# A change to a kernel

A Trainium2 kernel in raw Bass. Each change is traced through the code before it is run; then its result is given, and at the end why.

## The inputs

The reference program's inputs, by name, type and shape:

~~~text
x: float32 [16, 256, 256]
ctx_1024: float32 [16, 77, 256]
L0_xattn_Wq: float32 [256, 256]
L0_xattn_bq: float32 [256]
L0_xattn_Wk: float32 [256, 256]
L0_xattn_bk: float32 [256]
L0_xattn_Wv: float32 [256, 256]
L0_xattn_bv: float32 [256]
L0_xattn_Wo: float32 [256, 256]
L0_xattn_bo: float32 [256]
L0_ffn_gate_w: float32 [8, 256]
L0_ffn_lb_bias: float32 [8]
L0_ffn_w1: float32 [8, 256, 256]
L0_ffn_w2: float32 [8, 256, 256]
L0_ffn_cfc: float32 [256, 256]
L0_ffn_cproj: float32 [256, 256]
~~~

## The kernel

This version passes the check below. Parts that the changes do not touch are left out, as marked.

~~~python
from contextlib import ExitStack
import concourse.bass as bass
import numpy as np
from concourse import mybir
F32 = mybir.dt.float32
BF16 = mybir.dt.bfloat16
I32 = mybir.dt.int32
U32 = mybir.dt.uint32
ALU = mybir.AluOpType
ACT = mybir.ActivationFunctionType
AX = mybir.AxisListType
P = 128
NK = 77
NH = 16
DH = 16
D = 256
KC = D // P
T = 2
TOK = T * P
E = 8
SW = 80
ROUNDS = 4
SPARE = 18
BANK = 512
SB = 3
ORDER = (8, 0, 1, 2, 3, 4, 5, 6, 7)
EXPERTS = E + 1
LN_EPS = 1e-5
class Signal:
    def __init__(self, sem, per):
        self.sem, self.per = sem, per
    def at(self, b, k=None):
        k = self.per if k is None else max(k, 0)
        value = (b + 1) * self.per + k
        return max(value, 0) if isinstance(value, int) else value
def xattn_moe_kernel(nc, x, ctx_in, wq, wk, wv, wo, bq, bk, bv, bo, gate_w, lb_bias, w1, w2, cfc, cproj,
                     ident_in, head_of_in, iota_in, keep_in, inv_k_in, out):
    NB = x.shape[0]
    sw_dram = nc.dram_tensor("sw_scratch", [E, TOK], F32, kind="Internal").ap()
    with ExitStack() as stack:
        def sb(name, shape, dt=F32):
            return stack.enter_context(nc.sbuf_tensor(name, shape, dt))
        def ps(name, shape):
            return stack.enter_context(nc.psum_tensor(name, shape, F32))
        signals = []
        def sig(name, per=1):
            signals.append(Signal(stack.enter_context(nc.semaphore(name)), per))
            return signals[-1]
        def plain(name):
            return stack.enter_context(nc.semaphore(name))
        wq_sb, wk_sb, wv_sb, wo_sb = (sb(n, [P, KC, D]) for n in ("wq_sb", "wk_sb", "wv_sb", "wo_sb"))
        w1_sb = sb("w1_sb", [P, E + 1, KC, D])
        w2_sb = sb("w2_sb", [P, E + 1, KC, D])
        gate_sb = sb("gate_sb", [P, KC, E])
        bq_sb, bk_sb = sb("bq_sb", [P, KC]), sb("bk_sb", [P, KC])
        bv_sb = sb("bv_sb", [NK, D])
        bo_sb = sb("bo_sb", [P, D])
        lb_sb = sb("lb_sb", [P, E])
        ident = sb("ident", [P, P])
        head_of = sb("head_of", [P, 8])
        iota = sb("iota", [P, E])
        keep = sb("keep", [P, NH * 8])
        inv_k = sb("inv_k", [P, NH * 8])
        ones = sb("ones", [P, 1])
        half_pow, neg_half_pow = sb("half_pow", [P, T * E]), sb("neg_half_pow", [P, T])
        x_sb = sb("x_sb", [P, 2, T, D])
        ctx_sb = sb("ctx_sb", [NK, D])
        ctxT = sb("ctxT", [P, KC, NK])
        kT = sb("kT", [P, KC, NK])
        k_diag = sb("k_diag", [P, KC, 8, NK])
        v_pad = sb("v_pad", [NK, 2, NH, 2 * DH])
        ln_stats, ln_mv, ln_rstd = sb("ln_stats", [P, T, 6]), sb("ln_mv", [P, T, 2]), sb("ln_rstd", [P, T])
        ln_veps, ln_minus, ln_shift = (sb(f"ln_{n}", [P, T]) for n in ("veps", "minus", "shift"))
        xn = sb("xn", [P, T, D])
        xnT = sb("xnT", [P, KC, TOK])
        qT = sb("qT", [P, KC, TOK])
        S = sb("S", [P, 2, T, NH, NK])
        top8 = sb("top8", [P, T, NH, 8])
        csum = sb("csum", [P, T, NH * 8])
        bounds = sb("bounds", [P, T, NH * 8])
        tau = sb("tau", [P, 2, T, NH])
        over = sb("over", [P, 2, T, NH, NK])
        attn = sb("attn", [P, T, NH, NK])
        signs = sb("signs", [P, 2, T, NH, SW], BF16)
        fold_a, fold_b = sb("fold_a", [P, T, NH, SW // 2], BF16), sb("fold_b", [P, T * NH, SW // 4], BF16)
        fsum, den = sb("fsum", [P, T * NH]), sb("den", [P, T * NH])
        rden, step = sb("rden", [P, T * NH]), sb("step", [P, T * NH])
        spare_f, spare_n, spare_r = (sb(f"spare_{n}", [P, T * NH]) for n in "fnr")
        tol, asum, unsettled = (sb(n, [P, T * NH]) for n in ("tol", "asum", "unsettled"))
        unsettled_any = sb("unsettled_any", [P, 1])
        unsettled_count = sb("unsettled_count", [1, 1], I32)
        attnT = sb("attnT", [NK, T, NH, P])
        OT = sb("OT", [P, KC, TOK])
        xb = sb("xb", [P, 2, T, D])
        x1 = sb("x1", [P, 2, T, D])
        f_stats, f_mv, f_rstd = sb("f_stats", [P, T, 6]), sb("f_mv", [P, T, 2]), sb("f_rstd", [P, T])
        f_veps, f_minus, f_shift = (sb(f"f_{n}", [P, T]) for n in ("veps", "minus", "shift"))
        x1n = sb("x1n", [P, T, D])
        x1nT = sb("x1nT", [P, 2, KC, TOK])
        biased, best = sb("biased", [P, T, E]), sb("best", [P, T, 8])
        best_at, best_f = sb("best_at", [P, T, 8], U32), sb("best_f", [P, T, 2])
        first, chosen = sb("first", [P, T, E]), sb("chosen", [P, T, E])
        sigm, wsel = sb("sigm", [P, T, E]), sb("wsel", [P, T, E])
        wsum, wrec, wnorm = sb("wsum", [P, T]), sb("wrec", [P, T]), sb("wnorm", [P, T, E])
        sw = sb("sw", [P, T, E])
        swT = sb("swT", [E, TOK])
        sw_all = sb("sw_all", [P, 2, E, TOK])
        g = sb("g", [P, 2, KC, TOK])
        hid = sb("hid", [P, 2, KC, TOK])
        y = sb("y", [P, T, D])
        s_ps = ps("s_ps", [P, SB, BANK])
        h_ps = ps("h_ps", [P, 2, KC, TOK])
        y_ps = ps("y_ps", [P, T, D])
        m_ps = ps("m_ps", [P, 2, BANK])
        w_att, w_ffn, consts, spare_step = (plain(n) for n in ("w_att_loaded", "w_ffn_loaded", "consts_set",
                                                               "spare_step"))
        x_loaded = [plain(f"x_loaded_{p}") for p in range(2)]
        ctx_loaded = sig("ctx_loaded", 16)
        sw_stored, sw_spread, out_stored = sig("sw_stored", 16), sig("sw_spread", 16), sig("out_stored", 16)
        ctxT_done, ctxT_taken = sig("ctxT_done"), sig("ctxT_taken")
        k_done, k_taken = sig("k_done"), sig("k_taken")
        v_done, v_taken = sig("v_done"), sig("v_taken", 2)
        xT_done, xT_taken = sig("xT_done", T), sig("xT_taken", T)
        q_done, q_taken = sig("q_done", KC), sig("q_taken", KC)
        o_done, o_taken = sig("o_done", T), sig("o_taken", T)
        count_done, count_taken = sig("count_done"), sig("count_taken")
        wo_done, x1_done = sig("wo_done", T), sig("x1_done", T)
        x1T_done, x1T_taken = sig("x1T_done", T), sig("x1T_taken", T)
        logits_done, logits_sigm = sig("logits_done"), sig("logits_sigm")
        swT_done, swT_taken = sig("swT_done"), sig("swT_taken")
        k_diag_ready = sig("k_diag_ready")
        s_done, s_taken = sig("s_done", T), sig("s_taken", T)
        veps_ready, rstd_ready, shift_ready = sig("veps_ready", T), sig("rstd_ready"), sig("shift_ready")
        xn_ready = sig("xn_ready", T)
        ln_chain = sig("ln_chain", 2 * T)
        top_chain = sig("top_chain", 3 * T)
        tau_first, tau_ready = sig("tau_first", T), sig("tau_ready", ROUNDS)
        over_ready, relu_done, sign_done = (sig(n, ROUNDS * T) for n in ("over_ready", "relu_done", "sign_done"))
        f_summed, signs_folded = sig("f_summed", ROUNDS * T), sig("signs_folded", ROUNDS * T)
        attn_over, attn_ready, attn_summed = (sig(n, T) for n in ("attn_over", "attn_ready", "attn_summed"))
        newton_chain = sig("newton_chain", 4 * ROUNDS)
        check_chain, unsettled_known, attn_checked = sig("check_chain", 4), sig("unsettled_known"), sig("attn_checked")
        aT_done, aT_taken = sig("aT_done", 4 * T), sig("aT_taken", 4 * T)
        xb_ready = sig("xb_ready")
        f_chain, f_veps_ready = sig("f_chain", 2 * T), sig("f_veps_ready", T)
        f_rstd_ready, f_shift_ready, x1n_ready = sig("f_rstd_ready"), sig("f_shift_ready"), sig("x1n_ready", T)
        gate_chain, w_ready, sw_ready = sig("gate_chain", 10), sig("w_ready"), sig("sw_ready")
        l1_done, gated, hid_ready, l2_done = (sig(n, EXPERTS) for n in ("l1_done", "gated", "hid_ready", "l2_done"))
        y_ready = sig("y_ready", T)
        def x_loads(b):
            return 8 * b + 16
        def rt(r, t):
            return r * T + t + 1
        def row(ap, n):
            return ap.rearrange("(a n) -> a n", a=1).broadcast_to([n, ap.shape[0]])
        def chunked(w):
            return w.rearrange("(k p) n -> p k n", p=P)
        waits_stood = {e: plain(f"waits_stood_{n}") for n, e in
                       (("dve", mybir.EngineType.DVE), ("sp", mybir.EngineType.SP))}
        def stand(eng):
            eng.sem_inc(waits_stood[eng.engine], 1)
        block = stack.enter_context(nc.Block())
        N_ATT_LOADS = 4 + 10
        N_CONSTS = 6
        def turns(eng, turn, first=None):
            if first is not None:
                first()
            turn(0, 0, 1, new=True)
            turn(1, 1, 0, new=True, mid=True)
            turn(2, 0, 1, new=True, mid=True, late=True)
            with eng.Fori(3, NB - 1, 2) as b:
                turn(b, 1, 0, new=True, mid=True, late=True, old=True)
                turn(b + 1, 0, 1, new=True, mid=True, late=True, old=True)
            turn(NB - 1, 1, 0, new=True, mid=True, late=True, old=True, ahead=False)
            turn(NB, 0, 1, mid=True, late=True, old=True)
            turn(NB + 1, 1, 0, late=True, old=True)
            turn(NB + 2, 0, 1, old=True)
        @block.sync
        def _(sp):
            def load_context(b):
                sp.wait_ge(ctxT_done.sem, ctxT_done.at(b - 1))
                stand(sp)
                sp.dma_start(ctx_sb[:], ctx_in[b]).then_inc(ctx_loaded.sem, 16)
            def load_x(b, p):
                sp.wait_ge(xn_ready.sem, xn_ready.at(b - 2))
                stand(sp)
                sp.wait_ge(xb_ready.sem, xb_ready.at(b - 2))
                stand(sp)
                sp.dma_start(x_sb[:, p], x[b].rearrange("(t p) d -> p t d", p=P)).then_inc(x_loaded[p], 16)
            def spread_weights(f, p):
                sp.wait_ge(swT_taken.sem, swT_taken.at(f))
                stand(sp)
                sp.dma_start(sw_dram[:], swT[:]).then_inc(sw_stored.sem, 16)
                sp.wait_ge(sw_stored.sem, sw_stored.at(f))
                stand(sp)
                sp.wait_ge(gated.sem, gated.at(f - 2))
                stand(sp)
                sp.dma_start(sw_all[:, p],
                             sw_dram.rearrange("(a e) n -> a (e n)", a=1).broadcast_to([P, E * TOK])
                             ).then_inc(sw_spread.sem, 16)
            def store(f):
                sp.wait_ge(y_ready.sem, y_ready.at(f))
                stand(sp)
                sp.dma_start(out[f].rearrange("(t p) d -> p t d", p=P), y[:]).then_inc(out_stored.sem, 16)
            def turn(b, p, q, new=False, late=False, old=False):
                if new:
                    load_context(b + 1)
                    load_x(b + 2, p)
                if late:
                    spread_weights(b - 2, p)
                if old:
                    store(b - 3)
            sp.dma_start(ctx_sb[:], ctx_in[0]).then_inc(ctx_loaded.sem, 16)
            sp.dma_start(x_sb[:, 0], x[0].rearrange("(t p) d -> p t d", p=P)).then_inc(x_loaded[0], 16)
            for dst, src in ((wk_sb, wk), (wv_sb, wv), (wq_sb, wq), (wo_sb, wo)):
                sp.dma_start(dst[:], chunked(src)).then_inc(w_att, 16)
            sp.dma_start(x_sb[:, 1], x[1].rearrange("(t p) d -> p t d", p=P)).then_inc(x_loaded[1], 16)
            turn(0, 0, 1, new=True)
            turn(1, 1, 0, new=True)
            turn(2, 0, 1, new=True, late=True)
            with sp.Fori(3, NB - 3, 2) as b:
                turn(b, 1, 0, new=True, late=True, old=True)
                turn(b + 1, 0, 1, new=True, late=True, old=True)
            turn(NB - 3, 1, 0, new=True, late=True, old=True)
            load_context(NB - 1)
            for b in range(NB - 2, NB + 3):
                turn(b, b % 2, 1 - b % 2, late=b < NB + 2, old=True)
            sp.wait_ge(out_stored.sem, out_stored.at(NB - 1))
        @block.gpsimd
        def _(pool):
            for s in signals:
                pool.sem_inc(s.sem, s.per)
            pool.sem_inc(x_loaded[1], 8)
            for t, v in ((ones, 1.0), (half_pow, 0.5), (neg_half_pow, -0.5)):
                pool.memset(t[:], v).then_inc(consts, 1)
            pool.wait_ge(w_att, 16 * N_ATT_LOADS)
            pool.dma_start(w1_sb[:, 0:E], w1.rearrange("e (k p) n -> p e k n", p=P)).then_inc(w_ffn, 16)
            pool.dma_start(w1_sb[:, E], chunked(cfc)).then_inc(w_ffn, 16)
            pool.dma_start(w2_sb[:, 0:E], w2.rearrange("e (k p) n -> p e k n", p=P)).then_inc(w_ffn, 16)
            pool.dma_start(w2_sb[:, E], chunked(cproj)).then_inc(w_ffn, 16)
            pool.dma_start(gate_sb[:], chunked(gate_w)).then_inc(w_ffn, 16)
            pool.wait_ge(consts, N_CONSTS)
            def new_rstd(b):
                pool.wait_ge(veps_ready.sem, veps_ready.at(b))
                pool.wait_ge(xn_ready.sem, xn_ready.at(b - 1))
                pool.tensor_tensor(ln_rstd[:], ln_veps[:], neg_half_pow[:], ALU.pow).then_inc(rstd_ready.sem, 1)
                pool.wait_ge(rstd_ready.sem, rstd_ready.at(b))
                pool.tensor_tensor(ln_shift[:], ln_minus[:], ln_rstd[:], ALU.mult).then_inc(shift_ready.sem, 1)
            def new_keys(b):
                pool.wait_ge(k_taken.sem, k_taken.at(b))
                pool.wait_ge(s_done.sem, s_done.at(b - 1))
                pool.tensor_tensor(k_diag[:],
                                   kT[:].rearrange("p c (o k) -> p c o k", o=1).broadcast_to([P, KC, 8, NK]),
                                   head_of[:].rearrange("p (c h o) -> p c h o", c=1, o=1).broadcast_to([P, KC, 8, NK]),
                                   ALU.mult).then_inc(k_diag_ready.sem, 1)
            def new_residual(b, p):
                pool.wait_ge(x_loaded[p], x_loads(b))
                pool.wait_ge(x1_done.sem, x1_done.at(b - 2))
                pool.tensor_tensor(xb[:, p], x_sb[:, p],
                                   bo_sb[:].rearrange("p (o d) -> p o d", o=1).broadcast_to([P, T, D]),
                                   ALU.add).then_inc(xb_ready.sem, 1)
            def minus_tau(dst, p, t):
                return pool.tensor_tensor(dst, S[:, p, t],
                                          tau[:, p, t].rearrange("p (h o) -> p h o", o=1).broadcast_to([P, NH, NK]),
                                          ALU.subtract)
            def subtract(b, p, r, t):
                if r:
                    pool.wait_ge(tau_ready.sem, tau_ready.at(b, r))
                else:
                    pool.wait_ge(tau_first.sem, tau_first.at(b, t + 1))
                    pool.wait_ge(tau_ready.sem, tau_ready.at(b - 2))
                minus_tau(over[:, p, t], p, t).then_inc(over_ready.sem, 1)
            def mid_subtract(m, p, t):
                pool.wait_ge(tau_ready.sem, tau_ready.at(m))
                pool.wait_ge(aT_done.sem, aT_done.at(m - 1))
                minus_tau(attn[:, t], p, t).then_inc(attn_over.sem, 1)
            def late_rstd(m):
                pool.wait_ge(f_veps_ready.sem, f_veps_ready.at(m))
                pool.wait_ge(x1n_ready.sem, x1n_ready.at(m - 1))
                pool.tensor_tensor(f_rstd[:], f_veps[:], neg_half_pow[:], ALU.pow).then_inc(f_rstd_ready.sem, 1)
                pool.wait_ge(f_rstd_ready.sem, f_rstd_ready.at(m))
                pool.tensor_tensor(f_shift[:], f_minus[:], f_rstd[:], ALU.mult).then_inc(f_shift_ready.sem, 1)
            def late_weight_roots(m):
                pool.wait_ge(w_ready.sem, w_ready.at(m))
                pool.wait_ge(swT_done.sem, swT_done.at(m - 1))
                pool.tensor_tensor(sw[:].rearrange("p t e -> p (t e)"), wnorm[:].rearrange("p t e -> p (t e)"),
                                   half_pow[:], ALU.pow).then_inc(sw_ready.sem, 1)
            def turn(b, p, q, new=False, mid=False, late=False, old=False, ahead=True):
                if new:
                    new_keys(b)
                if mid:
                    for t in range(T):
                        subtract(b - 1, q, 2, t)
                if new and ahead:
                    new_rstd(b + 1)
                if mid:
                    for t in range(T):
                        subtract(b - 1, q, 3, t)
                if new:
                    for t in range(T):
                        subtract(b, p, 0, t)
                if mid:
                    for t in range(T):
                        mid_subtract(b - 1, q, t)
                if late:
                    late_rstd(b - 2)
                if new:
                    new_residual(b, p)
                    for t in range(T):
                        subtract(b, p, 1, t)
                if late:
                    late_weight_roots(b - 2)
            turns(pool, turn, lambda: new_rstd(0))
        @block.scalar
        def _(act):
            for dst, src in ((ident, ident_in), (head_of, head_of_in), (iota, iota_in), (keep, keep_in),
                             (inv_k, inv_k_in), (bq_sb, bq), (bk_sb, bk)):
                act.dma_start(dst[:], src).then_inc(w_att, 16)
            act.dma_start(bv_sb[:], row(bv, NK)).then_inc(w_att, 16)
            act.dma_start(bo_sb[:], row(bo, P)).then_inc(w_att, 16)
            act.dma_start(lb_sb[:], row(lb_bias, P)).then_inc(w_att, 16)
            act.wait_ge(w_att, 16 * N_ATT_LOADS)
            act.activation(sigm[:, 0, :], iota[:], ACT.Sigmoid)
            def pair(bank):
                return m_ps[:, bank, 0:2 * P].rearrange("p (k n) -> p k n", k=2)
            def new_norm(b, p):
                act.wait_ge(shift_ready.sem, shift_ready.at(b))
                act.wait_ge(xT_done.sem, xT_done.at(b - 1))
                for t in range(T):
                    act.activation(xn[:, t], x_sb[:, p, t], ACT.Identity, bias=ln_shift[:, t:t + 1],
                                   scale=ln_rstd[:, t:t + 1]).then_inc(xn_ready.sem, 1)
            def late_norm(m, p):
                act.wait_ge(f_shift_ready.sem, f_shift_ready.at(m))
                act.wait_ge(x1T_done.sem, x1T_done.at(m - 1))
                for t in range(T):
                    act.activation(x1n[:, t], x1[:, p, t], ACT.Identity, bias=f_shift[:, t:t + 1],
                                   scale=f_rstd[:, t:t + 1]).then_inc(x1n_ready.sem, 1)
            def new_context(b):
                act.wait_ge(ctxT_done.sem, ctxT_done.at(b))
                act.wait_ge(v_done.sem, v_done.at(b - 1))
                act.activation(ctxT[:], m_ps[:, 0, 0:KC * NK].rearrange("p (k n) -> p k n", k=KC),
                               ACT.Copy).then_inc(ctxT_taken.sem, 1)
            def new_keys(b):
                act.wait_ge(k_done.sem, k_done.at(b))
                act.wait_ge(k_diag_ready.sem, k_diag_ready.at(b - 1))
                for c in range(KC):
                    last = act.activation(kT[:, c], m_ps[:, 1, c * NK:(c + 1) * NK], ACT.Identity,
                                          bias=bk_sb[:, c:c + 1])
                last.then_inc(k_taken.sem, 1)
            def new_turned(b, t):
                act.wait_ge(q_done.sem, q_done.at(b - 1))
                act.wait_ge(xT_done.sem, xT_done.at(b, t + 1))
                act.activation(xnT[:, :, t * P:(t + 1) * P], pair(t), ACT.Copy).then_inc(xT_taken.sem, 1)
            def new_queries(b):
                act.wait_ge(s_done.sem, s_done.at(b - 1))
                for c in range(KC):
                    act.wait_ge(q_done.sem, q_done.at(b, c + 1))
                    act.activation(qT[:, c], m_ps[:, c, 0:TOK], ACT.Identity, bias=bq_sb[:, c:c + 1]
                                   ).then_inc(q_taken.sem, 1)
            def new_scores(b, p, t):
                act.wait_ge(s_done.sem, s_done.at(b, t + 1))
                act.wait_ge(attn_checked.sem, attn_checked.at(b - 2))
                flat = S[:, p, t].rearrange("p h k -> p (h k)")
                act.activation(flat[:, 0:12 * NK].rearrange("p (a n) -> p a n", a=2), s_ps[:, 0:2, 0:6 * NK],
                               ACT.Copy, scale=DH ** -0.5)
                act.activation(flat[:, 12 * NK:], s_ps[:, 2, 0:4 * NK], ACT.Copy, scale=DH ** -0.5
                               ).then_inc(s_taken.sem, 1)
            def sign_relu(b, p, r, t):
                act.wait_ge(over_ready.sem, over_ready.at(b, rt(r, t)))
                if r:
                    act.wait_ge(signs_folded.sem, signs_folded.at(b, rt(r - 1, t)))
                else:
                    act.wait_ge(signs_folded.sem, signs_folded.at(b - 2))
                act.activation(signs[:, p, t, :, 0:NK], over[:, p, t], ACT.Sign).then_inc(sign_done.sem, 1)
                act.wait_ge(sign_done.sem, sign_done.at(b, rt(r, t)))
                act.activation(over[:, p, t], over[:, p, t], ACT.Relu).then_inc(relu_done.sem, 1)
            def mid_attention(m, t):
                act.wait_ge(attn_over.sem, attn_over.at(m, t + 1))
                act.activation(attn[:, t], attn[:, t], ACT.Relu).then_inc(attn_ready.sem, 1)
            def late_product(m, t):
                for i in range(4):
                    n = 4 * t + i
                    act.wait_ge(aT_done.sem, aT_done.at(m, n + 1))
                    act.wait_ge(o_done.sem, o_done.at(m - 1, t + 1))
                    act.activation(attnT[:, t, 4 * i:4 * i + 4, :],
                                   s_ps[0:NK, n % SB, :].rearrange("p (h n) -> p h n", h=4),
                                   ACT.Copy).then_inc(aT_taken.sem, 1)
                act.wait_ge(o_done.sem, o_done.at(m, t + 1))
                act.wait_ge(wo_done.sem, wo_done.at(m - 1))
                act.activation(OT[:, :, t * P:(t + 1) * P], pair(t), ACT.Copy).then_inc(o_taken.sem, 1)
            def late_turned(m, p):
                act.wait_ge(l1_done.sem, l1_done.at(m - 2))
                for t in range(T):
                    act.wait_ge(x1T_done.sem, x1T_done.at(m, t + 1))
                    act.activation(x1nT[:, p, :, t * P:(t + 1) * P], pair(t), ACT.Copy).then_inc(x1T_taken.sem, 1)
            def late_sigmoids(m):
                act.wait_ge(logits_done.sem, logits_done.at(m))
                act.wait_ge(w_ready.sem, w_ready.at(m - 1))
                act.activation(sigm[:].rearrange("p t e -> p (t e)"), m_ps[:, 0, 0:T * E],
                               ACT.Sigmoid).then_inc(logits_sigm.sem, 1)
            def late_roots(f):
                act.wait_ge(swT_done.sem, swT_done.at(f))
                act.wait_ge(sw_stored.sem, sw_stored.at(f - 1))
                act.activation(swT[:], m_ps[0:E, 1, 0:TOK], ACT.Copy).then_inc(swT_taken.sem, 1)
            def old_shared(f):
                act.wait_ge(l1_done.sem, l1_done.at(f, 1))
                act.activation(g[:, 0], h_ps[:, 0], ACT.Relu).then_inc(gated.sem, 1)
            def old_square(f, i):
                act.wait_ge(gated.sem, gated.at(f, i + 1))
                act.wait_ge(l2_done.sem, l2_done.at(f, i - 1))
                act.activation(hid[:, i % 2], g[:, i % 2], ACT.Square).then_inc(hid_ready.sem, 1)
            def turn(b, p, q, new=False, mid=False, late=False, old=False, ahead=True):
                def square(i):
                    if old and i == 0:
                        old_shared(b - 3)
                    if old:
                        old_square(b - 3, i)
# ... lines 418 to 456 left out
                if mid:
                    mid_attention(b - 1, 1)
                square(7)
                if new and ahead:
                    new_norm(b + 1, q)
                if new:
                    sign_relu(b, p, 1, 0)
                square(8)
                if new:
                    sign_relu(b, p, 1, 1)
                if late:
                    late_roots(b - 2)
            turns(act, turn, lambda: new_norm(0, 0))
        @block.tensor
        def _(pe):
            pe.wait_ge(w_att, 16 * N_ATT_LOADS)
            pe.wait_ge(consts, N_CONSTS)
            def late_roots(f, new):
                pe.wait_ge(sw_ready.sem, sw_ready.at(f))
                pe.wait_ge(x1T_taken.sem, x1T_taken.at(f))
                if new:
                    pe.wait_ge(v_taken.sem, v_taken.at(f + 2))
                for t in range(T):
                    last = pe.transpose(m_ps[0:E, 1, t * P:(t + 1) * P], sw[:, t, :], ident[:])
                last.then_inc(swT_done.sem, 1)
            def new_context(b):
                pe.wait_ge(ctx_loaded.sem, ctx_loaded.at(b))
                pe.wait_ge(gate_chain.sem, gate_chain.at(b - 3, 1))
                for k in range(KC):
                    last = pe.transpose(m_ps[:, 0, k * NK:(k + 1) * NK], ctx_sb[:, k * P:(k + 1) * P],
                                        ident[0:NK, 0:NK])
                last.then_inc(ctxT_done.sem, 1)
            def new_keys(b):
                pe.wait_ge(ctxT_taken.sem, ctxT_taken.at(b))
                pe.wait_ge(v_taken.sem, v_taken.at(b - 1))
                pe.wait_ge(swT_taken.sem, swT_taken.at(b - 3))
                for c in range(KC):
                    for k in range(KC):
                        last = pe.matmul(m_ps[:, 1, c * NK:(c + 1) * NK], wk_sb[:, k, c * P:(c + 1) * P],
                                         ctxT[:, k, :], start=(k == 0), stop=(k == KC - 1))
                last.then_inc(k_done.sem, 1)
            def new_values(b, late):
                pe.wait_ge(q_taken.sem, q_taken.at(b))
                if late:
                    pe.wait_ge(x1T_taken.sem, x1T_taken.at(b - 2))
                for k in range(KC):
                    last = pe.matmul(m_ps[0:NK, 1, 0:D], ctxT[:, k, :], wv_sb[:, k, :],
                                     start=(k == 0), stop=(k == KC - 1))
                last.then_inc(v_done.sem, 1)
            def new_turned(b, t):
                pe.wait_ge(xn_ready.sem, xn_ready.at(b, t + 1))
                if t:
                    pe.wait_ge(k_taken.sem, k_taken.at(b))
                for k in range(KC):
                    last = pe.transpose(m_ps[:, t, k * P:(k + 1) * P], xn[:, t, k * P:(k + 1) * P], ident[:])
                last.then_inc(xT_done.sem, 1)
            def new_queries(b):
                pe.wait_ge(xT_taken.sem, xT_taken.at(b))
                for c in range(KC):
                    for k in range(KC):
                        last = pe.matmul(m_ps[:, c, 0:TOK], wq_sb[:, k, c * P:(c + 1) * P], xnT[:, k, :],
                                         start=(k == 0), stop=(k == KC - 1))
                    last.then_inc(q_done.sem, 1)
            def new_scores(b, t):
                pe.wait_ge(q_taken.sem, q_taken.at(b))
                pe.wait_ge(k_diag_ready.sem, k_diag_ready.at(b))
                if t:
                    pe.wait_ge(s_taken.sem, s_taken.at(b, t))
                else:
                    pe.wait_ge(aT_taken.sem, aT_taken.at(b - 3))
                for c, h0, n, bank, col in ((0, 0, 6, 0, 0), (0, 6, 2, 1, 0), (1, 0, 4, 1, 2), (1, 4, 4, 2, 0)):
                    last = pe.matmul(s_ps[:, bank, col * NK:(col + n) * NK], qT[:, c, t * P:(t + 1) * P],
                                     k_diag[:, c, h0:h0 + n, :].rearrange("p h k -> p (h k)"),
                                     start=True, stop=True)
                last.then_inc(s_done.sem, 1)
            def late_unsettled(m):
                pe.wait_ge(unsettled_known.sem, unsettled_known.at(m))
                pe.wait_ge(y_ready.sem, y_ready.at(m - 2))
                pe.matmul(y_ps[0:1, 0, 0:1], unsettled_any[:], ones[:], start=True, stop=True
                          ).then_inc(count_done.sem, 1)
            def late_product(m, p, t, new):
                pe.wait_ge(attn_checked.sem, attn_checked.at(m))
                if new:
                    pe.wait_ge(s_taken.sem, s_taken.at(m + 2))
                else:
                    pe.wait_ge(gate_chain.sem, gate_chain.at(m - 1, 1))
                for i in range(4):
                    n = 4 * t + i
                    pe.wait_ge(aT_taken.sem, aT_taken.at(m, n - SB + 1))
                    for j in range(4):
                        last = pe.transpose(s_ps[0:NK, n % SB, j * P:(j + 1) * P], attn[:, t, 4 * i + j, :], ident[:])
                    last.then_inc(aT_done.sem, 1)
                for i in range(4):
                    pe.wait_ge(aT_taken.sem, aT_taken.at(m, 4 * t + i + 1))
                    for j in (0, 2, 1, 3):
                        h = 4 * i + j
                        c, quad = h // 8, h % 8 // 2
                        last = pe.matmul(m_ps[32 * quad:32 * quad + 32, t, c * P:(c + 1) * P], v_pad[:, p, h, :],
                                         attnT[:, t, h, :], start=(h % 2 == 0), stop=(h % 2 == 1))
                last.then_inc(o_done.sem, 1)
            def late_output(m):
                for t in range(T):
                    pe.wait_ge(o_taken.sem, o_taken.at(m, t + 1))
                    for c in range(KC):
                        last = pe.matmul(m_ps[:, t, 0:D], OT[:, c, t * P:(t + 1) * P], wo_sb[:, c, :],
                                         start=(c == 0), stop=(c == KC - 1))
                    last.then_inc(wo_done.sem, 1)
            def late_turned(m):
                for t in range(T):
                    pe.wait_ge(x1n_ready.sem, x1n_ready.at(m, t + 1))
                    for k in range(KC):
                        last = pe.transpose(m_ps[:, t, k * P:(k + 1) * P], x1n[:, t, k * P:(k + 1) * P], ident[:])
                    last.then_inc(x1T_done.sem, 1)
            def late_route(m, p):
                pe.wait_ge(w_ffn, 16 * 5)
                pe.wait_ge(x1T_taken.sem, x1T_taken.at(m))
                for t in range(T):
                    for k in range(KC):
                        last = pe.matmul(m_ps[:, 0, t * E:(t + 1) * E], x1nT[:, p, k, t * P:(t + 1) * P],
                                         gate_sb[:, k, :], start=(k == 0), stop=(k == KC - 1))
                last.then_inc(logits_done.sem, 1)
            def layer1(f, p, i):
                e = ORDER[i]
                if i == 0:
                    pe.wait_ge(w_ffn, 16 * 5)
                pe.wait_ge(gated.sem, gated.at(f, i - 1))
                for c in range(KC):
                    for k in range(KC):
                        last = pe.matmul(h_ps[:, i % 2, c, :], w1_sb[:, e, k, c * P:(c + 1) * P], x1nT[:, p, k, :],
                                         start=(k == 0), stop=(k == KC - 1))
                last.then_inc(l1_done.sem, 1)
            def layer2(f, i, late):
                e = ORDER[i]
                pe.wait_ge(hid_ready.sem, hid_ready.at(f, i + 1))
                if i == 0:
                    pe.wait_ge(y_ready.sem, y_ready.at(f - 1))
                    if late:
                        pe.wait_ge(count_taken.sem, count_taken.at(f + 1))
                for t in range(T):
                    for c in range(KC):
                        last = pe.matmul(y_ps[:, t, :], hid[:, i % 2, c, t * P:(t + 1) * P], w2_sb[:, e, c, :],
                                         start=(i == 0 and t == 0 and c == 0),
                                         stop=(i == EXPERTS - 1 and c == KC - 1), skip_group_check=True)
                last.then_inc(l2_done.sem, 1)
            def turn(b, p, q, new=False, mid=False, late=False, old=False, ahead=True):
                def l1(i):
                    if old:
                        layer1(b - 3, q, i)
                def l2(i):
                    if old:
                        layer2(b - 3, i, late)
                if new:
                    new_context(b)
                l1(0)
                if late:
                    late_unsettled(b - 2)
                if new:
                    new_keys(b)
                    new_turned(b, 0)
                l1(1)
                if new:
                    new_turned(b, 1)
                l2(0)
                if new:
                    new_queries(b)
                l1(2)
                if new:
                    new_scores(b, 0)
                l2(1)
# ... lines 626 to 656 left out
        def _(dve):
            for t, v in ((v_pad, 0.0), (signs[:, :, :, :, NK:SW - 1], 26.0), (signs[:, :, :, :, SW - 1:], 25.0)):
                dve.memset(t[:], v).then_inc(consts, 1)
            dve.wait_ge(w_att, 16 * N_ATT_LOADS)
            dve.wait_ge(consts, N_CONSTS)
            def norm_stats(b, t, src, stats, mv, minus, veps, chain, ready):
                dve.bn_stats(stats[:, t], src).then_inc(chain.sem, 1)
                dve.wait_ge(chain.sem, chain.at(b, 2 * t + 1))
                stand(dve)
                dve.bn_aggr(mv[:, t], stats[:, t]).then_inc(chain.sem, 1)
                dve.wait_ge(chain.sem, chain.at(b, 2 * t + 2))
                dve.tensor_scalar(minus[:, t:t + 1], mv[:, t, 0:1], -1.0, None, ALU.mult)
                dve.tensor_scalar(veps[:, t:t + 1], mv[:, t, 1:2], LN_EPS, None, ALU.add).then_inc(ready.sem, 1)
            def new_stats(b, p):
                dve.wait_ge(x_loaded[p], x_loads(b))
                dve.wait_ge(shift_ready.sem, shift_ready.at(b - 1))
                for t in range(T):
                    norm_stats(b, t, x_sb[:, p, t], ln_stats, ln_mv, ln_minus, ln_veps, ln_chain, veps_ready)
            def new_values(b, p):
                dve.wait_ge(v_done.sem, v_done.at(b))
                dve.wait_ge(o_done.sem, o_done.at(b - 2))
                src = m_ps[0:NK, 1, 0:D].rearrange("p (a j d) -> p a j d", j=2, d=DH)
                bias = bv_sb[:].rearrange("p (a j d) -> p a j d", j=2, d=DH)
                for j in range(2):
                    dst = v_pad[:, p].rearrange("p (a j) d -> p a j d", j=2)[:, :, j, j * DH:(j + 1) * DH]
                    dve.tensor_tensor(dst, src[:, :, j, :], bias[:, :, j, :], ALU.add).then_inc(v_taken.sem, 1)
            def new_tau(b, p, t):
                dve.wait_ge(s_taken.sem, s_taken.at(b, t + 1))
                stand(dve)
                for h in range(NH):
# ... lines 687 to 721 left out
            def flat(ap):
                return ap.rearrange("p t h -> p (t h)")
            def mid_tolerance(m, p):
                tau_m = flat(tau[:, p])
                dve.wait_ge(tau_ready.sem, tau_ready.at(m))
                dve.scalar_tensor_tensor(tol[:], tau_m, -1.0, tau_m, ALU.mult, ALU.max).then_inc(check_chain.sem, 1)
                dve.wait_ge(check_chain.sem, check_chain.at(m, 1))
                dve.tensor_scalar(tol[:], tol[:], 1.0, 5e-7, ALU.max, ALU.mult).then_inc(check_chain.sem, 1)
                dve.wait_ge(check_chain.sem, check_chain.at(m, 2))
                dve.tensor_tensor(tol[:], tol[:], den[:], ALU.mult).then_inc(check_chain.sem, 1)
            def mid_check(m):
                for t in range(T):
                    dve.wait_ge(attn_ready.sem, attn_ready.at(m, t + 1))
                    dve.tensor_reduce(asum[:, t * NH:(t + 1) * NH], attn[:, t], AX.X, ALU.add
                                      ).then_inc(attn_summed.sem, 1)
                dve.wait_ge(check_chain.sem, check_chain.at(m, 3))
                dve.wait_ge(attn_summed.sem, attn_summed.at(m))
                dve.scalar_tensor_tensor(unsettled[:], asum[:], -1.0, tol[:], ALU.add, ALU.is_gt
                                         ).then_inc(check_chain.sem, 1)
                dve.wait_ge(check_chain.sem, check_chain.at(m, 4))
                dve.tensor_reduce(unsettled_any[:], unsettled[:], AX.X, ALU.add).then_inc(unsettled_known.sem, 1)
            def late_verdict(m):
                dve.wait_ge(count_done.sem, count_done.at(m))
                dve.tensor_copy(unsettled_count[:], y_ps[0:1, 0, 0:1]).then_inc(count_taken.sem, 1)
            def late_settle(m, p):
                dve.wait_ge(count_taken.sem, count_taken.at(m))
                stand(dve)
                count = dve.value_load(unsettled_count[0:1, 0:1], min_val=0, max_val=P * T * NH)
                with dve.If(count > 0):
                    spare_steps(p)
                dve.engine_nop().then_inc(attn_checked.sem, 1)
            def spare_steps(p):
                all_s, all_r = (a.rearrange("p t h k -> p (t h) k") for a in (S[:, p], attn[:]))
                tau_m = flat(tau[:, p])
                tau_row = tau_m.rearrange("p (h o) -> p h o", o=1).broadcast_to([P, T * NH, NK])
                K = 9
                with dve.Fori(0, SPARE) as s:
# ... lines 759 to 783 left out
            def late_stats(m, p):
                dve.wait_ge(f_shift_ready.sem, f_shift_ready.at(m - 1))
                dve.wait_ge(xb_ready.sem, xb_ready.at(m))
                for t in range(T):
                    dve.wait_ge(wo_done.sem, wo_done.at(m, t + 1))
                    dve.tensor_tensor(x1[:, p, t], m_ps[:, t, 0:D], xb[:, p, t], ALU.add).then_inc(x1_done.sem, 1)
                for t in range(T):
                    dve.wait_ge(x1_done.sem, x1_done.at(m, t + 1))
                    norm_stats(m, t, x1[:, p, t], f_stats, f_mv, f_minus, f_veps, f_chain, f_veps_ready)
            def late_gate(m):
                dve.wait_ge(logits_sigm.sem, logits_sigm.at(m))
                dve.tensor_tensor(biased[:], m_ps[:, 0, 0:T * E].rearrange("p (t e) -> p t e", t=T),
                                  lb_sb[:].rearrange("p (o e) -> p o e", o=1).broadcast_to([P, T, E]),
                                  ALU.add).then_inc(gate_chain.sem, 1)
                dve.wait_ge(gate_chain.sem, gate_chain.at(m, 1))
# ... lines 799 to 828 left out
                dve.tensor_tensor(wnorm[:], wsel[:],
                                  wrec[:].rearrange("p (t o) -> p t o", o=1).broadcast_to([P, T, E]),
                                  ALU.mult).then_inc(w_ready.sem, 1)
            def old_gates(f, p, i):
                e = ORDER[i]
                if i == 1:
                    dve.wait_ge(sw_spread.sem, sw_spread.at(f))
                    dve.wait_ge(gated.sem, gated.at(f, 1))
                dve.wait_ge(l1_done.sem, l1_done.at(f, i + 1))
                dve.wait_ge(hid_ready.sem, hid_ready.at(f, i - 1))
                dve.scalar_tensor_tensor(g[:, i % 2], h_ps[:, i % 2], 0.0,
                                         sw_all[:, p, e:e + 1, :].broadcast_to([P, KC, TOK]),
                                         ALU.max, ALU.mult).then_inc(gated.sem, 1)
            def old_finish(f, p):
                dve.wait_ge(l2_done.sem, l2_done.at(f))
                dve.wait_ge(out_stored.sem, out_stored.at(f - 1))
                for t in range(T):
                    dve.tensor_tensor(y[:, t], y_ps[:, t, :], x1[:, p, t], ALU.add).then_inc(y_ready.sem, 1)
            def turn(b, p, q, new=False, mid=False, late=False, old=False, ahead=True):
                def gates(i):
                    if old:
                        old_gates(b - 3, q, i)
                def newton_and_gates(stage, b, p, r, i):
                    if stage:
                        newton(b, p, r, lambda: gates(i))
                    else:
                        gates(i)
                def verdict():
                    if late:
                        late_verdict(b - 2)
                if mid:
                    newton(b - 1, q, 1, verdict)
                else:
                    verdict()
                gates(1)
                if new and ahead:
                    new_stats(b + 1, q)
                if late:
                    late_settle(b - 2, p)
                newton_and_gates(mid, b - 1, q, 2, 2)
                if new:
                    new_tau(b, p, 0)
                gates(3)
                if new:
                    new_tau(b, p, 1)
                newton_and_gates(mid, b - 1, q, 3, 4)
                if mid:
                    mid_tolerance(b - 1, q)
                if late:
                    late_stats(b - 2, p)
                gates(5)
                newton_and_gates(new, b, p, 0, 6)
                gates(7)
                if late:
                    late_gate(b - 2)
                if new:
                    new_values(b, p)
                gates(8)
                if mid:
                    mid_check(b - 1)
                if old:
                    old_finish(b - 3, q)
            turns(dve, turn, lambda: new_stats(0, 0))
def kernel(**inputs):
    import concourse.bacc as bacc
    from concourse.bass_utils import run_bass_kernel_spmd
    a = {k.replace("L0_xattn_", "").replace("L0_ffn_", ""): np.ascontiguousarray(v) for k, v in inputs.items()}
    def turned(w):
        return np.ascontiguousarray(np.swapaxes(w, -1, -2))
    arrays = {
        "x": a["x"], "ctx": a["ctx_1024"], "wq": a["Wq"], "wk": a["Wk"], "wv": a["Wv"], "wo": a["Wo"],
        "bq": turned(a["bq"].reshape(KC, P)), "bk": turned(a["bk"].reshape(KC, P)), "bv": a["bv"], "bo": a["bo"],
        "gate_w": turned(a["gate_w"]), "lb_bias": a["lb_bias"], "w1": turned(a["w1"]), "w2": turned(a["w2"]),
        "cfc": turned(a["cfc"]), "cproj": turned(a["cproj"]),
        "ident": np.eye(P, dtype=np.float32),
        "head_of": np.repeat(np.eye(8, dtype=np.float32), DH, axis=0),
        "iota": np.tile(np.arange(E, dtype=np.float32), (P, 1)),
        "keep": np.tile(np.array([0] + [1] * 7, np.float32), (P, NH)),
        "inv_k": np.tile((1.0 / np.arange(1, 9)).astype(np.float32), (P, NH)),
    }
    nc = bacc.Bacc("TRN2", target_bir_lowering=False, num_devices=1)
    args = [nc.dram_tensor(f"in_{n}", v.shape, mybir.dt.from_np(v.dtype), kind="ExternalInput").ap()
            for n, v in arrays.items()]
    out = nc.dram_tensor("out_y", a["x"].shape, F32, kind="ExternalOutput").ap()
    xattn_moe_kernel(nc, *args, out)
    r = run_bass_kernel_spmd(nc, [{f"in_{n}": v for n, v in arrays.items()}], core_ids=[0])
    return r.results[0]["out_y"]
~~~

## The check

Each version is built for the chip and then run in the instruction-level simulator with its race detector on. The run must end, and the outputs must be finite and agree with the reference within bounds. A version can fail by a data race, a semaphore race, a deadlock, NaN or inf, wrong values, a read of memory that it has not written, or a refusal by the build. The simulator fills memory that was never written with NaN and refuses most reads of bytes that still belong to an earlier tile.

## Change 1, to the kernel above

~~~diff
--- before.py
+++ after.py
@@ -23,6 +23,9 @@
 SPARE = 18
 BANK = 512
 SB = 3
+HALF = P // 2
+GH = HALF // DH
+PLACES = (0, 1, 2, 3, 14, 15, 4, 5, 6, 7, 12, 13, 8, 9, 10, 11)
 ORDER = (8, 0, 1, 2, 3, 4, 5, 6, 7)
 EXPERTS = E + 1
 LN_EPS = 1e-5
@@ -57,7 +60,7 @@
         bo_sb = sb("bo_sb", [P, D])
         lb_sb = sb("lb_sb", [P, E])
         ident = sb("ident", [P, P])
-        head_of = sb("head_of", [P, 8])
+        head_of = sb("head_of", [P, GH])
         iota = sb("iota", [P, E])
         keep = sb("keep", [P, NH * 8])
         inv_k = sb("inv_k", [P, NH * 8])
@@ -67,7 +70,7 @@
         ctx_sb = sb("ctx_sb", [NK, D])
         ctxT = sb("ctxT", [P, KC, NK])
         kT = sb("kT", [P, KC, NK])
-        k_diag = sb("k_diag", [P, KC, 8, NK])
+        k_diag = sb("k_diag", [P, KC, GH, NK])
         v_pad = sb("v_pad", [NK, 2, NH, 2 * DH])
         ln_stats, ln_mv, ln_rstd = sb("ln_stats", [P, T, 6]), sb("ln_mv", [P, T, 2]), sb("ln_rstd", [P, T])
         ln_veps, ln_minus, ln_shift = (sb(f"ln_{n}", [P, T]) for n in ("veps", "minus", "shift"))
@@ -129,7 +132,7 @@
         logits_done, logits_sigm = sig("logits_done"), sig("logits_sigm")
         swT_done, swT_taken = sig("swT_done"), sig("swT_taken")
         k_diag_ready = sig("k_diag_ready")
-        s_done, s_taken = sig("s_done", T), sig("s_taken", T)
+        s_front, s_done, s_taken = sig("s_front", T), sig("s_done", T), sig("s_taken", T)
         veps_ready, rstd_ready, shift_ready = sig("veps_ready", T), sig("rstd_ready"), sig("shift_ready")
         xn_ready = sig("xn_ready", T)
         ln_chain = sig("ln_chain", 2 * T)
@@ -250,8 +253,8 @@
                 pool.wait_ge(k_taken.sem, k_taken.at(b))
                 pool.wait_ge(s_done.sem, s_done.at(b - 1))
                 pool.tensor_tensor(k_diag[:],
-                                   kT[:].rearrange("p c (o k) -> p c o k", o=1).broadcast_to([P, KC, 8, NK]),
-                                   head_of[:].rearrange("p (c h o) -> p c h o", c=1, o=1).broadcast_to([P, KC, 8, NK]),
+                                   kT[:].rearrange("p c (o k) -> p c o k", o=1).broadcast_to([P, KC, GH, NK]),
+                                   head_of[:].rearrange("p (c h o) -> p c h o", c=1, o=1).broadcast_to([P, KC, GH, NK]),
                                    ALU.mult).then_inc(k_diag_ready.sem, 1)
             def new_residual(b, p):
                 pool.wait_ge(x_loaded[p], x_loads(b))
@@ -524,10 +527,16 @@
                     pe.wait_ge(s_taken.sem, s_taken.at(b, t))
                 else:
                     pe.wait_ge(aT_taken.sem, aT_taken.at(b - 3))
-                for c, h0, n, bank, col in ((0, 0, 6, 0, 0), (0, 6, 2, 1, 0), (1, 0, 4, 1, 2), (1, 4, 4, 2, 0)):
-                    last = pe.matmul(s_ps[:, bank, col * NK:(col + n) * NK], qT[:, c, t * P:(t + 1) * P],
-                                     k_diag[:, c, h0:h0 + n, :].rearrange("p h k -> p (h k)"),
+                for c, r, h0, n, bank, col in ((0, 0, 0, 4, 0, 0), (0, 1, 0, 4, 1, 0), (1, 0, 0, 4, 2, 0),
+                                               (1, 1, 2, 2, 0, 4), (1, 1, 0, 2, 1, 4)):
+                    rows = slice(r * HALF, (r + 1) * HALF)
+                    if (c, bank) == (1, 0):
+                        pe.wait_ge(s_front.sem, s_front.at(b, t + 1))
+                    last = pe.matmul(s_ps[:, bank, col * NK:(col + n) * NK], qT[rows, c, t * P:(t + 1) * P],
+                                     k_diag[rows, c, h0:h0 + n, :].rearrange("p h k -> p (h k)"),
                                      start=True, stop=True)
+                    if (c, bank) == (0, 0):
+                        last.then_inc(s_front.sem, 1)
                 last.then_inc(s_done.sem, 1)
             def late_unsettled(m):
                 pe.wait_ge(unsettled_known.sem, unsettled_known.at(m))
@@ -549,10 +558,11 @@
                 for i in range(4):
                     pe.wait_ge(aT_taken.sem, aT_taken.at(m, 4 * t + i + 1))
                     for j in (0, 2, 1, 3):
-                        h = 4 * i + j
+                        place = 4 * i + j
+                        h = PLACES[place]
                         c, quad = h // 8, h % 8 // 2
                         last = pe.matmul(m_ps[32 * quad:32 * quad + 32, t, c * P:(c + 1) * P], v_pad[:, p, h, :],
-                                         attnT[:, t, h, :], start=(h % 2 == 0), stop=(h % 2 == 1))
+                                         attnT[:, t, place, :], start=(h % 2 == 0), stop=(h % 2 == 1))
                 last.then_inc(o_done.sem, 1)
             def late_output(m):
                 for t in range(T):
@@ -901,7 +911,7 @@
         "gate_w": turned(a["gate_w"]), "lb_bias": a["lb_bias"], "w1": turned(a["w1"]), "w2": turned(a["w2"]),
         "cfc": turned(a["cfc"]), "cproj": turned(a["cproj"]),
         "ident": np.eye(P, dtype=np.float32),
-        "head_of": np.repeat(np.eye(8, dtype=np.float32), DH, axis=0),
+        "head_of": np.tile(np.repeat(np.eye(GH, dtype=np.float32), DH, axis=0), (2, 1)),
         "iota": np.tile(np.arange(E, dtype=np.float32), (P, 1)),
         "keep": np.tile(np.array([0] + [1] * 7, np.float32), (P, NH)),
         "inv_k": np.tile((1.0 / np.arange(1, 9)).astype(np.float32), (P, NH)),
~~~

### Trace

1. The hunks, in order.
 - Constants: `HALF` = 64, `GH` = 64 // 16 = 4, `PLACES`, a list of 16 heads.
 - `head_of` shrinks from [P, 8] to [P, 4].
 - `k_diag` shrinks from [P, 2, 8, 77] to [P, 2, 4, 77].
 - A new semaphore `s_front` with per = 2.
 - Pool `new_keys`: broadcasts take `GH` in place of 8.
 - PE `new_scores`: five matmuls with 64 contraction rows replace four with 128; s_ps banks 0 to 2; `s_front` is incremented and waited on.
 - PE `late_product`: `v_pad` is indexed by `PLACES[place]`, `attnT` by `place`; m_ps bank t.
 - Host: `head_of` data changes.

2. Constants and shapes. The host array is `np.tile(np.repeat(np.eye(4), 16, axis=0), (2, 1))`: 4 x 4 becomes 64 x 4, then 128 x 4. It matches `sb("head_of", [P, GH])`, and `act.dma_start(dst[:], src)` covers all of it. Rows 0-63 mark column p // 16 and rows 64-127 mark (p - 64) // 16.

3. Pool `new_keys`. kT broadcasts to [128, 2, 4, 77], head_of to the same, and the output is `k_diag[:]` whole. Every byte is written before `k_diag_ready` rises. Row p of chunk c, slot h holds kT where (p % 64) // 16 == h, else 0. Hence half r, slot h of chunk c is head 8c + 4r + h.

4. The five score matmuls, by hand.
 - (0,0,0,4,0,0): rows 0-63, heads 0-3, bank 0, columns 0 to 307.
 - (0,1,0,4,1,0): rows 64-127, heads 4-7, bank 1, columns 0 to 307.
 - (1,0,0,4,2,0): rows 0-63, heads 8-11, bank 2, columns 0 to 307.
 - (1,1,2,2,0,4): rows 64-127, heads 14, 15, bank 0, columns 308 to 461.
 - (1,1,0,2,1,4): rows 64-127, heads 12, 13, bank 1, columns 308 to 461.
 Largest end is 462 fp32, inside a 512 bank. Dropping the other 64 rows drops only products with zeros, since those rows belong to other heads. Stationary and moving operands share the same row slice, starting at 0 or 64, which the Trainium skill on TensorE lists as row tile starts (0/32/64/96). The output begins at partition 0 with M = 128. The operands are legal by that rule.

5. What does the reader get? ACT copies `s_ps[:, 0:2, 0:6 * NK]` to S places 0-11, then `s_ps[:, 2, 0:4 * NK]` to places 12-15. Places 0-5 are heads 0,1,2,3,14,15; 6-11 are 4,5,6,7,12,13; 12-15 are 8,9,10,11. That is `PLACES` exactly, entry by entry. All 462 + 462 + 308 columns are freshly written.

6. Do two row tiles write one bank at once? The Trainium skill on PSUM says writes from different row tiles into one bank × quadrant collide. Bank 0 is written by rows 0-63 (first) and by rows 64-127 (fourth). Bank 1 is written twice from rows 64-127, the same row tile. Bank 2 is written once. So only bank 0 mixes tiles. The first carries `last.then_inc(s_front.sem, 1)` because (c, bank) == (0, 0); the fourth is the only (1, 0) and is preceded by `pe.wait_ge(s_front.sem, s_front.at(b, t + 1))`. A matmul's own increment fires at completion, so the fourth starts after the first has ended.

7. Values of `s_front`. Pool adds per = 2 at the start, since the signal is in `signals`. b=0, t=0: at = 1*2 + 1 = 3, reached by 2 + 1. b=0, t=1: 4, after the second increment. b=3, t=0: 8 + 1 = 9; increments before that: 2 + 6 + 1 = 9. At the last new turn b=NB-1, t=1: 2NB + 2 = 2 + 2NB. Each wait needs every increment issued so far, and the next PE increment is issued only behind the wait, so no other increment can meet it. Deadlock question: the increment comes from an earlier instruction of the same queue, which depends on nothing later. Closed. One extra semaphore brings the total to about 74.

8. `start=True` on all five. The fourth clears the has_written bits of bank 0, data intact; nothing accumulates on the first's columns afterwards. The fifth does the same to bank 1. No loss.

9. Does `s_done` on the fifth still cover the others? The third works on rows 0-63 with 308 columns, while the fourth and fifth run on the other half with 154 each. ACT reads bank 2 and Pool overwrites `k_diag` on `s_done`. The Trainium skill on TensorE states that matmuls complete in program order, concurrent row tiles included, and that a single increment on the last is sound. By column counts too, the fourth and fifth together stream 308 and start no earlier than the third's neighbours on the other half. So the third is finished when `s_done` rises.

10. Neighbouring users of s_ps. At t=1 the first matmul waits `s_taken.at(b, 1)`, raised after ACT's second copy; the ACT queue is FIFO. At t=0 it waits `aT_taken.at(b - 3)`, which covers all eight transposes of that stage. Those full-row transposes come after `s_taken.at(m + 2)` or the end of scores. No full-row write meets a half-row write in s_ps without ACT between. layer1 and layer2 work that `turn` places around them goes to h_ps and y_ps, other banks. Part of PE's `turn` is left out; the waits above travel with the functions.

11. Between scores and product. tau is per place; `minus_tau`, Sign, Relu and the asum reduction treat places alike. `keep` and `inv_k` are tiled NH times, the same for each place. new_tau, newton and spare_steps are partly left out; the printed lines tie no constant to a particular head.

12. `late_product` reordered. Transposes fill `attnT` in chunk i with places 4i to 4i+3, and the wait `aT_taken.at(m, 4 * t + i + 1)` covers them. The j order 0,2,1,3 gives:
 - i=0: heads 0,2,1,3: c 0, quads 0,1,0,1.
 - i=1: heads 14,4,15,5: (c1, q3), (c0, q2), again each.
 - i=2: heads 6,12,7,13: (c0, q3), (c1, q2), again each.
 - i=3: heads 8,10,9,11: (c1, q0), (c1, q1), again each.
 All eight (c, quad) pairs appear, even head first with start, odd head second with stop.

13. Zero regions. start clears one bank × quadrant across both c. Quadrant 3 opens with head 14, closes with 15, then opens with 6; quadrant 2 opens with 4, closes with 5, then opens with 12. At no time are two groups open in one quadrant, so no partial sum is overwritten. `v_pad[:, p, h, :]` uses the real head, whose 16 columns sit in the half set by h % 2; the paired heads are adjacent, so OT has its original row order for `wo_sb`.

14. Weighing. The mapping of heads, shapes and counts agrees everywhere printed. The riskiest new access is the fourth matmul's write into bank 0 from the other row half, closed by the wait on `s_front` before it. A lesser remainder is whether the race detector accepts `s_done` for the third matmul on the other row tile; in-order completion closes it on the chip. The forecast is that this version passes.

Verdict before the run: it passes the check (chance of passing: 84 in 100).

### Result

The version passed the check. It also gave the right result on a Trainium2 chip.

## Why change 1 passed

A near version failed with a data race:

~~~text
PsumBankConflict: PSUM bank conflict (core 0): PE WRITE(s_ps) and the earlier PE WRITE(s_ps) both use PSUM bank 0, partitions 0-31, and nothing orders them: the earlier instruction is PE instruction #15 and engine PE is only synchronized with PE instructions through #14. PSUM collision: two Tensor Engine matmuls from different row tiles (stationary operands at SBUF partitions 0 and 64, tiling mode 64x128) write the same PSUM bank quadrant (partitions 0-127 and 0-127) without ordering. The PE array runs different row tiles of one tiling mode concurrently; on trn2 this is NRT error 1004 (PSUM_COLLISION) at 4 or more fp32 columns per matmul and silently wrong sums at 1-2 columns.
[cut]
~~~

From that version to this one:

~~~diff
--- before.py
+++ after.py
@@ -133,5 +133,5 @@
         swT_done, swT_taken = sig("swT_done"), sig("swT_taken")
         k_diag_ready = sig("k_diag_ready")
-        s_done, s_taken = sig("s_done", T), sig("s_taken", T)
+        s_front, s_done, s_taken = sig("s_front", T), sig("s_done", T), sig("s_taken", T)
         veps_ready, rstd_ready, shift_ready = sig("veps_ready", T), sig("rstd_ready"), sig("shift_ready")
         xn_ready = sig("xn_ready", T)
@@ -531,7 +531,11 @@
                                                (1, 1, 2, 2, 0, 4), (1, 1, 0, 2, 1, 4)):
                     rows = slice(r * HALF, (r + 1) * HALF)
+                    if (c, bank) == (1, 0):
+                        pe.wait_ge(s_front.sem, s_front.at(b, t + 1))
                     last = pe.matmul(s_ps[:, bank, col * NK:(col + n) * NK], qT[rows, c, t * P:(t + 1) * P],
                                      k_diag[rows, c, h0:h0 + n, :].rearrange("p h k -> p (h k)"),
                                      start=True, stop=True)
+                    if (c, bank) == (0, 0):
+                        last.then_inc(s_front.sem, 1)
                 last.then_inc(s_done.sem, 1)
             def late_unsettled(m):
~~~

The riskiest place is PSUM bank 0 of `s_ps`. In each call of `new_scores` it is written by the matmul `(0, 0, 0, 4, 0, 0)`, whose operands start at partition 0, and by `(1, 1, 2, 2, 0, 4)`, whose operands start at partition 64. These are two row tiles writing the same bank and quadrants; disjoint columns (0 to 307 and 308 to 461) do not help. The PSUM skill page states the rule, and the message repeats it: different row tiles may not write one bank quadrant at the same time, and software must order them.

The order comes from `last.then_inc(s_front.sem, 1)` on the first matmul and `pe.wait_ge(s_front.sem, s_front.at(b, t + 1))` before the fourth. The increment sits on the matmul itself, so it marks completion.

The near version lacks `s_front`, its increment and its wait, and nothing else differs. Its message names two PE writes to `s_ps`, bank 0, with stationary operands at partitions 0 and 64: the pair is this first and fourth matmul, since the fourth alone writes bank 0 from partition 64. Bank 1 is written twice, both times from rows 64-127, and bank 2 once, so neither needs a wait.

The head order holds too: `PLACES` lists the heads as the banks are copied into `S`, and `late_product` uses it for `v_pad`.

The trace in hindsight. Step 6 decided it: only bank 0 mixes row tiles, and the `s_front` wait orders the pair. Step 7's values (3, 4, 9, 2NB + 2) recount correctly, and step 13's openings of quadrants 2 and 3 hold.

Step 10 miscounts where it says that `aT_taken.at(b - 3)` "covers all eight transposes of that stage": the stage has eight groups of four transposes, 32 in all, with one `aT_taken` increment for each group. The wait still covers all of them, so the step's conclusion holds.

Step 11 left new_tau, newton and spare_steps open; the right result shows that they tie nothing to a head that upsets the check. Step 14's doubt, whether `s_done` covers the third matmul, is settled for the checker by the pass; for the chip it rests on the TensorE page's in-order completion.

To carry over. When a matmul is cut into row tiles (operands at partitions 0 and 64), list the row tile of every write to each PSUM bank quadrant, and for each bank quadrant with two tiles of one tiling mode find a wait or an explicit drain that orders the later matmul after the earlier one's completion, such as a wait on a semaphore that the earlier matmul itself increments.
